# A change to a kernel

A Trainium2 kernel in raw Bass. Each change is traced through the code before it is run; then its result is given, and at the end why.

## The inputs

The reference program's inputs, by name, type and shape:

~~~text
dense_ctx: float32 [2048, 16]
ids: int32 [2048, 40]
tbl_0: float32 [125000, 64]
tbl_1: float32 [125000, 64]
tbl_2: float32 [125000, 64]
tbl_3: float32 [1000, 64]
tbl_4: float32 [1000, 64]
tbl_5: float32 [1250, 64]
tbl_6: float32 [1250, 64]
tbl_7: float32 [12500, 64]
tbl_8: float32 [1250, 64]
tbl_9: float32 [12500, 64]
tbl_10: float32 [1250, 64]
tbl_11: float32 [1250, 64]
tbl_12: float32 [1250, 64]
tbl_13: float32 [1250, 64]
tbl_14: float32 [1000, 64]
tbl_15: float32 [1000, 64]
tbl_16: float32 [12500, 64]
tbl_17: float32 [12500, 64]
tbl_18: float32 [12500, 64]
tbl_19: float32 [1000, 64]
tbl_20: float32 [1250, 64]
tbl_21: float32 [1250, 64]
tbl_22: float32 [12500, 64]
tbl_23: float32 [1250, 64]
tbl_24: float32 [1250, 64]
tbl_25: float32 [1000, 64]
tbl_26: float32 [12500, 64]
tbl_27: float32 [1250, 64]
tbl_28: float32 [1250, 64]
tbl_29: float32 [1000, 64]
tbl_30: float32 [1000, 64]
tbl_31: float32 [1000, 64]
tbl_32: float32 [1000, 64]
tbl_33: float32 [1000, 64]
tbl_34: float32 [1250, 64]
tbl_35: float32 [1250, 64]
tbl_36: float32 [1000, 64]
tbl_37: float32 [1000, 64]
tbl_38: float32 [1250, 64]
tbl_39: float32 [1000, 64]
W_top1: float32 [796, 512]
b_top1: float32 [512]
W_top2: float32 [512, 256]
b_top2: float32 [256]
W_top3: float32 [256, 1]
L0_rec_param: float32 [64, 780, 64]
~~~

## The kernel

This version passes the check below. Lines that stand in the diff are not repeated here, as marked.

~~~python
from contextlib import ExitStack
import concourse.bass as bass
from concourse import mybir
F32 = mybir.dt.float32
F32R = mybir.dt.float32r
I32 = mybir.dt.int32
ALU = mybir.AluOpType
ACT = mybir.ActivationFunctionType
P = 128
E = 64
FIELDS = 40
BATCH = 2048
DENSE = 16
H1, H2 = 512, 256
TILES = FIELDS // 2
NB = 512
CHUNKS = BATCH // NB
BT = NB // P
UNITS = [(m, k) for m in range(TILES) for k in range(m + 1)]
NU = len(UNITS)
# ... lines 21 to 86 stand in the diff
        def ps(name, shape):
# ... lines 88 to 127 stand in the diff
        transposed = sem("transposed")
        q_hi_ready = sem("q_hi_ready")
        q_ready = sem("q_ready")
# ... lines 131 to 437 stand in the diff
    from concourse.bass_utils import run_bass_kernel_spmd
    tables = [np.ascontiguousarray(inputs[f"tbl_{f}"]) for f in range(FIELDS)]
    ids = np.asarray(inputs["ids"]).reshape(CHUNKS, BT, P, FIELDS)
    idx = np.ascontiguousarray(ids.transpose(2, 0, 3, 1).reshape(P, CHUNKS * IDX))
    order = []
    for u, jj, half in BLOCKS:
# ... lines 444 to 450 stand in the diff
        t, r = z_row(b)
# ... lines 452 to 463 stand in the diff
        "w3c": np.ascontiguousarray(np.asarray(inputs["W_top3"]).reshape(H2 // P, P).T),
    }
    nc = bacc.Bacc("TRN2", target_bir_lowering=False, num_devices=1)
    def dram(name, a):
        return nc.dram_tensor(name, a.shape, mybir.dt.from_np(a.dtype), kind="ExternalInput").ap()
    table_aps = [dram(f"tbl_{f}", a) for f, a in enumerate(tables)]
    aps = {name: dram(name, a) for name, a in arrays.items()}
    out = nc.dram_tensor("y_out_dram", (1, BATCH), F32, kind="ExternalOutput").ap()
    bilinear_tower(nc, table_aps, aps["idx"], aps["dense_t"], aps["weights"], aps["w1z"], aps["b1c"], aps["w2p"],
                   aps["b2c"], aps["w3c"], out)
    arrays.update({f"tbl_{f}": a for f, a in enumerate(tables)})
    r = run_bass_kernel_spmd(nc, [arrays], core_ids=[0])
    return r.results[0]["y_out_dram"].reshape(BATCH, 1)
~~~

## The check

Each version is built for the chip and then run in the instruction-level simulator with its race detector on. The run must end, and the outputs must be finite and agree with the reference within bounds. A version can fail by a data race, a semaphore race, a deadlock, NaN or inf, wrong values, a read of memory that it has not written, or a refusal by the build. The simulator fills memory that was never written with NaN and refuses most reads of bytes that still belong to an earlier tile.

## Change 1, to the kernel above

~~~diff
--- before.py
+++ after.py
@@ -21,66 +21,79 @@
 BLOCKS = [(u, jj, k == m) for u, (m, k) in enumerate(UNITS) for jj in ((0, 1) if k < m else (1,))]
 NBLK = len(BLOCKS)
 BLOCKS_OF = [[b for b, (v, _, _) in enumerate(BLOCKS) if v == u] for u in range(NU)]
+ALL_UNITS = CHUNKS * NU
+ALL_TILES = CHUNKS * TILES
+LAST_ROW = NU - TILES
 IDX = FIELDS * BT
 PIECE = 10
 NPIECE = NBLK // PIECE
 PW = PIECE * P
-RAW_SLOTS, W_SLOTS = 2, 4
-G_SLOTS = 10
+RAW_SLOTS, W_SLOTS = 2, 3
+G_SLOTS = 8
 Q_SLOTS = 5
 T_SLOTS = 3
-PROD_SLOTS = 10
+PROD_SLOTS = 11
 LAG = 3
-ZB = 64
-ZT = -(-NBLK // ZB)
-DENSE_ROW = 16
-GROUPS = 4
-SUMS = 2 * GROUPS
-START = 1
+SUMS = 16
+COLS = 4
+GROUPS = NBLK // SUMS
+Z_FIRST = [0, 4, 8, 12, 16, 20, 23, 25]
+ZT = len(Z_FIRST) - 1
+Z_SLOTS = ZT + 2
+DENSE_TILE = 5
+DENSE_AT = (24, 56)
+DENSE_PART = 8
 HEAD_TILES = 4
-HEAD_PIECES = 3
-TOWER_AT = 15
-HEAD_GATHERS = 10
-POOL_FROM = 9
-LAST = NU - TILES
-LAST_BLOCK = BLOCKS_OF[LAST][0]
-HEAD_AT = [LAST + 6 + 3 * t for t in range(HEAD_TILES)]
-PREP_LEAD = 7
-SUB_DELAY = 2
+TOWER_ROW = 7
+KH1, KH2 = H1 // P, H2 // P
+STEPS = KH1 + KH2 + 1
 def pair(i, j):
     return i * FIELDS - i * (i + 1) // 2 + j - i - 1
-def z_row(b):
-    t, v = divmod(b, ZB)
-    return t, 32 * (v % GROUPS) + 2 * (v // GROUPS)
 def first_unit(m):
     return m * (m + 1) // 2
-def units_through_piece(n):
-    return BLOCKS[PIECE * (n + 1) - 1][0] + 1 if n >= 0 else 0
-def sums_before(u):
-    return -(-(BLOCKS_OF[u][-1] + 1) // SUMS) * SUMS if u >= 0 else 0
-def prep_unit(m):
-    assert HEAD_TILES ** 2 - (HEAD_TILES - 1) ** 2 >= PREP_LEAD
-    return max(first_unit(s) for s in range(m) if m * m - s * s >= PREP_LEAD)
-def prep_plan():
-    transposes, splits = {}, {}
-    for m in range(HEAD_TILES, TILES):
-        transposes.setdefault(prep_unit(m), []).append(m)
-        splits.setdefault(min(prep_unit(m) + SUB_DELAY, first_unit(m)), []).append(m)
-    return transposes, splits
-def pool_plan():
-    gather_time, lead, tower_time = 20, 10, 48
-    needed = {m: BLOCKS_OF[prep_unit(m)][0] for m in range(HEAD_TILES, TILES)}
-    needed.update({TILES + t: LAST_BLOCK + 2 * (u - LAST) for t, u in enumerate(HEAD_AT)})
-    needed.update({TILES + m: NBLK + tower_time + needed[m] for m in range(HEAD_TILES, HEAD_GATHERS)})
-    tasks, start = [], float("inf")
-    for m in reversed(range(HEAD_GATHERS, TILES + HEAD_GATHERS)):
-        start = min(needed[m], start) - gather_time
-        tasks.append((start - lead, "gather", m))
-    for n in range(HEAD_PIECES, NPIECE):
-        tasks.append((PIECE * (n - HEAD_PIECES) + 3, "split", n))
-    return [(kind, n) for _, kind, n in sorted(tasks)]
+def z_tile_of(g):
+    return max(t for t in range(ZT) if Z_FIRST[t] <= g)
+def z_row(b):
+    t = z_tile_of(b // SUMS)
+    v = b - Z_FIRST[t] * SUMS
+    return t, 32 * (v % COLS) + 2 * (v // COLS)
+def first_of_tile(tile):
+    c, m = divmod(tile, TILES)
+    return c * NU + first_unit(m)
+def prep_at(tile):
+    c, m = divmod(tile, TILES)
+    if c == 0 and m < HEAD_TILES + 1:
+        return first_unit(m)
+    if c == 0 and m < 10:
+        return first_unit(m) - 2
+    if m < HEAD_TILES:
+        return (c - 1) * NU + LAST_ROW + 6 + 3 * m
+    return c * NU + first_unit(m - 1) + 1
+def remainder_at(tile):
+    return min(prep_at(tile) + 2, first_of_tile(tile))
+def units_through_piece(piece):
+    c, n = divmod(piece, NPIECE)
+    return c * NU + BLOCKS[PIECE * (n + 1) - 1][0] + 1
+def group_at(group):
+    c, g = divmod(group, GROUPS)
+    return c * NU + BLOCKS[SUMS * g + SUMS - 1][0] + LAG
+def groups_before(unit):
+    c, u = divmod(unit, NU)
+    return c * GROUPS + BLOCKS_OF[u][-1] // SUMS + 1
+def step_units(c, s):
+    n = ZT if s < KH1 else KH1 if s < KH1 + KH2 else KH2
+    at = (c + 1) * NU + first_unit(TOWER_ROW + s) + 4
+    return [at + i // 2 for i in range(n)]
+BANK_ORDER = [key for _, key in sorted(
+    [(prep_at(t), ("tile", t)) for t in range(ALL_TILES)]
+    + [(step_units(c, s)[0], ("step", c * STEPS + s)) for c in range(CHUNKS - 1) for s in range(STEPS)])]
+TILES_AT = {}
+for _t in range(ALL_TILES):
+    TILES_AT.setdefault(prep_at(_t), []).append(_t)
+REMAINDERS_AT = {}
+for _t in range(ALL_TILES):
+    REMAINDERS_AT.setdefault(remainder_at(_t), []).append(_t)
 def bilinear_tower(nc, tables, idx, dense_t, weights, w1z, b1c, w2p, b2c, w3c, out):
-    prep_before, split_before = prep_plan()
     with ExitStack() as ctx:
         def sb(name, shape, dt=F32):
             return ctx.enter_context(nc.sbuf_tensor(name, shape, dt))
@@ -88,40 +101,37 @@
             return ctx.enter_context(nc.psum_tensor(name, shape, F32))
         def sem(name):
             return ctx.enter_context(nc.semaphore(name))
-        idx_now = sb("idx_now", [P, IDX], I32)
+        split_w = nc.dram_tensor("split_w", (E, NPIECE, 2, PW), F32).ap()
+        idx_all = sb("idx_all", [P, CHUNKS * IDX], I32)
         rows = sb("rows", [P, G_SLOTS, BT, 2 * E])
         e_t = sb("e_t", [P, TILES, NB])
         q_even = sb("q_even", [P, Q_SLOTS, NB], F32R)
         q_odd = sb("q_odd", [P, Q_SLOTS, NB], F32R)
-        w_raw = sb("w_raw", [P, RAW_SLOTS, PW])
-        w_hi = sb("w_hi", [P, W_SLOTS, PW], F32R)
-        w_lo = sb("w_lo", [P, W_SLOTS, PW], F32R)
+        w_split = sb("w_split", [P, W_SLOTS, 2, PW], F32R)
         prod = sb("prod", [P, PROD_SLOTS, 2, NB])
-        z_t = sb("z_t", [P, ZT, NB])
-        w1 = sb("w1", [P, ZT, H1])
-        w2 = sb("w2", [P, H1 // P, H2])
-        w3 = sb("w3", [P, H2 // P])
-        b1 = sb("b1", [P, H1 // P])
-        b2 = sb("b2", [P, H2 // P])
-        h1 = prod[:, 0:2, :, :].rearrange("p s a n -> p (s a) n")
-        h2 = prod[:, 2, :, :]
-        y = z_t[0:1, 0, :]
-        dense = sb("dense", [DENSE, NB])
+        z_t = sb("z_t", [P, Z_SLOTS, NB])
+        w1 = sb("w1", [P, ZT * H1])
+        w2 = sb("w2", [P, KH1, H2])
+        w3 = sb("w3", [P, KH2])
+        b1 = sb("b1", [P, KH1])
+        b2 = sb("b2", [P, KH2])
+        h1 = sb("h1", [P, KH1, NB])
+        h2 = sb("h2", [P, KH2, NB])
         ident = sb("ident", [P, P])
         strip = sb("strip", [P, 62])
-        place = sb("place", [DENSE, 32])
+        w_raw = w1[:, 0:RAW_SLOTS * PW].rearrange("p (s w) -> p s w", s=RAW_SLOTS)
+        y = h1[0:1, 0, :]
         t_ps = [ps(f"t_ps{i}", [P, 2, NB]) for i in range(T_SLOTS)]
         z_ps = ps("z_ps", [P, NB])
         tr_ps = ps("tr_ps", [P, NB])
         consts = sem("consts")
         strip_written = sem("strip_written")
-        idx_taken = sem("idx_taken")
-        first_idx_in = sem("first_idx_in")
         idx_in = sem("idx_in")
         mlp_in = sem("mlp_in")
-        slot_reused = sem("slot_reused")
         gathered = [sem(f"gathered{i}") for i in range(G_SLOTS)]
         raw_in = [sem(f"raw_in{i}") for i in range(RAW_SLOTS)]
+        w_saved = [sem(f"w_saved{i}") for i in range(W_SLOTS)]
+        w_in = [sem(f"w_in{i}") for i in range(W_SLOTS)]
         dense_in = sem("dense_in")
         w_hi_ready = sem("w_hi_ready")
         w_lo_ready = sem("w_lo_ready")
@@ -131,307 +141,293 @@
         t_ready = sem("t_ready")
         t_free = sem("t_free")
         summed = sem("summed")
-        dense_placed = sem("dense_placed")
         z_copied = sem("z_copied")
-        h1_ps = sem("h1_ps")
-        h1_ready = sem("h1_ready")
-        h2_ps = sem("h2_ps")
-        h2_ready = sem("h2_ready")
-        y_ps = sem("y_ps")
-        y_ready = sem("y_ready")
+        step_ps = sem("step_ps")
+        step_done = sem("step_done")
         y_out = sem("y_out")
         block = ctx.enter_context(nc.Block())
         @block.sync
         def _(sp):
-            def load_piece(c, n):
-                cols = weights[:, (n % NPIECE) * PW:(n % NPIECE + 1) * PW]
+            def load_raw(n):
+                cols = weights[:, n * PW:(n + 1) * PW]
                 for half in range(2):
                     sp.dma_start(w_raw[E * half:E * half + E, n % RAW_SLOTS, :], cols).then_inc(
                         raw_in[n % RAW_SLOTS], 16)
-            sp.dma_start(idx_now[:, :], idx[:, 0:IDX]).then_inc(first_idx_in, 16)
+            def save_split(n):
+                sp.dma_start(split_w[:, n, :, :], w_split[0:E, n % W_SLOTS, :, :].bitcast(F32)).then_inc(
+                    w_saved[n % W_SLOTS], 16)
+            def load_split(piece):
+                slot, n = piece % W_SLOTS, piece % NPIECE
+                for half in range(2):
+                    sp.dma_start(w_split[E * half:E * half + E, slot, :, :].bitcast(F32), split_w[:, n, :, :]).then_inc(
+                        w_in[slot], 16)
+            sp.dma_start(idx_all[:, :], idx).then_inc(idx_in, 16)
             for n in range(RAW_SLOTS):
-                load_piece(0, n)
-            with sp.Fori(0, CHUNKS) as c:
-                for n in range(RAW_SLOTS, NPIECE):
-                    sp.wait_ge(w_lo_ready, c * NPIECE + n - RAW_SLOTS + 1)
-                    load_piece(c, n)
-                    if n == TOWER_AT:
-                        with sp.If(c < 1):
-                            for dst, src in ((b1[:, :], b1c), (b2[:, :], b2c), (w3[:, :], w3c),
-                                             (w2[:, :, :], w2p), (w1[:, :, :], w1z)):
-                                sp.dma_start(dst, src).then_inc(mlp_in, 16)
-                with sp.If(c < CHUNKS - 1):
-                    for n in range(NPIECE, NPIECE + RAW_SLOTS):
-                        sp.wait_ge(w_lo_ready, c * NPIECE + n - RAW_SLOTS + 1)
-                        load_piece(c, n)
+                load_raw(n)
+            for n in range(NPIECE):
+                sp.wait_ge(w_lo_ready, n + 1)
+                if n + RAW_SLOTS < NPIECE:
+                    load_raw(n + RAW_SLOTS)
+                save_split(n)
+            for dst, src in ((b1[:, :], b1c), (b2[:, :], b2c), (w3[:, :], w3c), (w2[:, :, :], w2p), (w1[:, :], w1z)):
+                sp.dma_start(dst, src).then_inc(mlp_in, 16)
+            for n in range(NPIECE - W_SLOTS, NPIECE):
+                sp.wait_ge(w_saved[n % W_SLOTS], 16 * (n // W_SLOTS + 1))
+            for piece in range(NPIECE, CHUNKS * NPIECE):
+                sp.wait_ge(t_ready, units_through_piece(piece - W_SLOTS))
+                load_split(piece)
         @block.gpsimd
         def _(pool):
             nc.gpsimd.memset(ident[:, :], 0.0).then_inc(consts, 1)
-            nc.gpsimd.memset(place[:, :], 0.0).then_inc(consts, 1)
-            pool.wait_ge(consts, 2)
+            pool.wait_ge(consts, 1)
             nc.gpsimd.affine_select(out=ident[:, :], in_=ident[:, :], compare_op=ALU.not_equal, fill=1.0,
                                     base=0, pattern=[[-1, P]], channel_multiplier=1).then_inc(consts, 1)
-            nc.gpsimd.affine_select(out=place[:, :], in_=place[:, :], compare_op=ALU.not_equal, fill=1.0,
-                                    base=DENSE_ROW, pattern=[[-1, 32]], channel_multiplier=1).then_inc(consts, 1)
-            def gather(c, m, slot_taken):
-                slot = m % G_SLOTS
-                if slot_taken:
-                    pool.wait_ge(transposed, c * TILES + m - G_SLOTS + 1)
-                    pool.sem_inc(slot_reused, 1)
+            pool.wait_ge(idx_in, 16)
+            for tile in range(ALL_TILES):
+                c, m = divmod(tile, TILES)
+                slot = tile % G_SLOTS
+                if tile >= G_SLOTS:
+                    pool.wait_ge(transposed, tile - G_SLOTS + 1)
                 for f in range(2):
                     for t in range(BT):
-                        col = ((m % TILES) * 2 + f) * BT + t
+                        col = c * IDX + (m * 2 + f) * BT + t
                         nc.gpsimd.indirect_dma_start(
-                            out=rows[:, slot, t, E * f:E * f + E], out_offset=None, in_=tables[(m % TILES) * 2 + f],
-                            in_offset=bass.IndirectOffsetOnAxis(ap=idx_now[:, col:col + 1], axis=0),
+                            out=rows[:, slot, t, E * f:E * f + E], out_offset=None, in_=tables[m * 2 + f],
+                            in_offset=bass.IndirectOffsetOnAxis(ap=idx_all[:, col:col + 1], axis=0),
                         ).then_inc(gathered[slot], 16)
-            def split(c, n):
-                if n in (HEAD_PIECES, POOL_FROM):
-                    pool.wait_ge(w_lo_ready, c * NPIECE + n)
-                pool.wait_ge(w_hi_ready, c * NPIECE + n + 1)
-                nc.gpsimd.tensor_tensor(w_lo[:, n % W_SLOTS, :], w_raw[:, n % RAW_SLOTS, :],
-                                        w_hi[:, n % W_SLOTS, :].bitcast(F32), ALU.subtract).then_inc(w_lo_ready, 1)
-            plan = pool_plan()
-            turn = plan.index(("gather", TILES))
-            pool.wait_ge(first_idx_in, 16)
-            for m in range(HEAD_GATHERS):
-                gather(0, m, False)
-            with pool.Fori(0, CHUNKS) as c:
-                for at, (kind, n) in enumerate(plan):
-                    if at == turn:
-                        with pool.If(c < CHUNKS - 1):
-                            for slot in range(G_SLOTS):
-                                pool.wait_ge(gathered[slot], (c + 1) * (TILES // G_SLOTS) * 2 * BT * 16)
-                            following = nc.s_assert_within(c + 1, 1, CHUNKS - 1)
-                            pool.dma_start(idx_now[:, :], idx[:, bass.ds(following * IDX, IDX)]).then_inc(
-                                idx_in, 16)
-                            pool.wait_ge(idx_in, (c + 1) * 16)
-                            pool.sem_inc(idx_taken, 1)
-                    if kind == "split" and n < POOL_FROM:
-                        with pool.If(c > 0):
-                            split(c, n)
-                    elif kind == "split":
-                        split(c, n)
-                    elif n < TILES:
-                        gather(c, n, n >= G_SLOTS)
-                    else:
-                        with pool.If(c < CHUNKS - 1):
-                            gather(c, n, True)
         @block.scalar
         def _(act):
-            def round_weights(c, n, slot_taken):
-                act.wait_ge(raw_in[n % RAW_SLOTS], (c * (NPIECE // RAW_SLOTS) + n // RAW_SLOTS + 1) * 32)
-                if slot_taken:
-                    act.wait_ge(t_ready, START + c * NU + units_through_piece(n - W_SLOTS))
-                nc.scalar.activation(w_hi[:, n % W_SLOTS, :], w_raw[:, n % RAW_SLOTS, :],
+            def round_weights(n):
+                slot = n % W_SLOTS
+                act.wait_ge(raw_in[n % RAW_SLOTS], 32 * (n // RAW_SLOTS + 1))
+                if n >= W_SLOTS:
+                    act.wait_ge(t_ready, units_through_piece(n - W_SLOTS))
+                    act.wait_ge(w_saved[slot], 16 * (n // W_SLOTS))
+                nc.scalar.activation(w_split[:, slot, 0, :], w_raw[:, n % RAW_SLOTS, :],
                                      ACT.Copy).then_inc(w_hi_ready, 1)
-            def prepare(c, m, slot_taken):
-                act.wait_ge(transposed, c * TILES + m + 1)
-                if m >= TILES:
-                    act.wait_ge(t_free, c * NU + (LAST + m - TILES) + 1 + T_SLOTS)
-                tile, slot = m % TILES, m % Q_SLOTS
-                nc.scalar.activation(e_t[:, tile, :], tr_ps[:, :], ACT.Copy)
-                if slot_taken:
-                    act.wait_ge(t_ready, START + c * NU + first_unit(m - Q_SLOTS + 1))
+            def prepare(tile):
+                c, m = divmod(tile, TILES)
+                slot = tile % Q_SLOTS
+                act.wait_ge(transposed, tile + 1)
+                if c > 0:
+                    act.wait_ge(t_free, (c - 1) * NU + LAST_ROW + m + 1)
+                nc.scalar.activation(e_t[:, m, :], tr_ps[:, :], ACT.Copy)
+                if tile >= Q_SLOTS:
+                    act.wait_ge(t_ready, first_of_tile(tile - Q_SLOTS + 1))
                 nc.scalar.activation(q_even[0:E, slot, :], tr_ps[0:E, :], ACT.Copy)
                 nc.scalar.activation(q_odd[E:P, slot, :], tr_ps[E:P, :], ACT.Copy).then_inc(q_hi_ready, 1)
             def copy_z(c, t):
-                if t < ZT - 1:
-                    act.wait_ge(summed, START + c * NBLK + (t + 1) * ZB)
+                slot = (c * ZT + t) % Z_SLOTS
+                act.wait_ge(summed, c * GROUPS + Z_FIRST[t + 1])
+                nc.scalar.activation(z_t[:, slot, :], z_ps[:, :], ACT.Copy).then_inc(z_copied, 1)
+                if t == DENSE_TILE:
+                    act.wait_ge(z_copied, c * ZT + t + 1)
+                    for part, row in enumerate(DENSE_AT):
+                        act.dma_start(z_t[row:row + DENSE_PART, slot, :],
+                                      dense_t[DENSE_PART * part:DENSE_PART * part + DENSE_PART,
+                                              c * NB:c * NB + NB]).then_inc(dense_in, 16)
+            def finish_step(c, s, src):
+                act.wait_ge(step_ps, c * STEPS + s + 1)
+                if s < KH1:
+                    if s == 0 and c > 0:
+                        act.wait_ge(y_out, 16 * c)
+                    nc.scalar.activation(h1[:, s, :], src, ACT.Relu, bias=b1[:, s:s + 1]).then_inc(step_done, 1)
+                elif s < KH1 + KH2:
+                    h = s - KH1
+                    nc.scalar.activation(h2[:, h, :], src, ACT.Relu, bias=b2[:, h:h + 1]).then_inc(step_done, 1)
                 else:
-                    act.wait_ge(dense_placed, START + c + 1)
-                nc.scalar.activation(z_t[:, t, :], z_ps[:, :], ACT.Copy).then_inc(z_copied, 1)
-            def tower(c):
-                act.wait_ge(mlp_in, 5 * 16)
-                for h in range(H1 // P):
-                    act.wait_ge(h1_ps, c * (H1 // P) + h + 1)
-                    nc.scalar.activation(h1[:, h, :], t_ps[h // 2][:, h % 2, :], ACT.Relu,
-                                         bias=b1[:, h:h + 1]).then_inc(h1_ready, 1)
-                for h in range(H2 // P):
-                    act.wait_ge(h2_ps, c * (H2 // P) + h + 1)
-                    nc.scalar.activation(h2[:, h, :], t_ps[2][:, h, :], ACT.Relu,
-                                         bias=b2[:, h:h + 1]).then_inc(h2_ready, 1)
-                act.wait_ge(y_ps, c + 1)
-                nc.scalar.activation(y, t_ps[2][0:1, 0, :], ACT.Copy).then_inc(y_ready, 1)
-                act.wait_ge(y_ready, START + c + 1)
-                act.dma_start(out[:, bass.ds(c * NB, NB)], y).then_inc(y_out, 16)
-                act.wait_ge(y_out, (c + 1) * 16)
-            act.sem_inc(z_copied, START)
-            act.sem_inc(y_ready, START)
-            for n in range(HEAD_PIECES):
-                round_weights(0, n, False)
-            prepare(0, 0, False)
-            with act.Fori(0, CHUNKS) as c:
-                act.wait_ge(dense_placed, START + c)
-                act.dma_start(dense[:, :], dense_t[:, bass.ds(c * NB, NB)]).then_inc(dense_in, 16)
-                for u, (m, k) in enumerate(UNITS):
-                    if k == 0 and 0 < m < HEAD_TILES:
-                        with act.If(c < 1):
-                            prepare(c, m, False)
-                    for tile in prep_before.get(u, ()):
-                        prepare(c, tile, tile >= Q_SLOTS)
-                    if u in HEAD_AT:
-                        with act.If(c < CHUNKS - 1):
-                            prepare(c, TILES + HEAD_AT.index(u), True)
+                    nc.scalar.activation(y, src[0:1, :], ACT.Copy).then_inc(step_done, 1)
+                    act.wait_ge(step_done, (c + 1) * STEPS)
+                    act.dma_start(out[:, c * NB:c * NB + NB], y).then_inc(y_out, 16)
+            for n in range(W_SLOTS - 1):
+                round_weights(n)
+            mlp_waited = False
+            for unit in range(ALL_UNITS + LAG + 1):
+                c, u = divmod(unit, NU)
+                for tile in TILES_AT.get(unit, ()):
+                    prepare(tile)
+                if c == 0:
                     for b in BLOCKS_OF[u]:
-                        if b % PIECE == 0:
-                            n = b // PIECE + HEAD_PIECES
-                            if n < NPIECE:
-                                round_weights(c, n, True)
-                            elif n < NPIECE + HEAD_PIECES - 1:
-                                with act.If(c < CHUNKS - 1):
-                                    round_weights(c, n, True)
-                    for b in BLOCKS_OF[max(u - LAG - 1, 0)]:
-                        if u > LAG and b % ZB == ZB - 1:
-                            copy_z(c, b // ZB)
-                copy_z(c, ZT - 1)
-                with act.If(c < CHUNKS - 1):
-                    round_weights(c, NPIECE + HEAD_PIECES - 1, True)
-                tower(c)
+                        if b % PIECE == 0 and b // PIECE + W_SLOTS - 1 < NPIECE:
+                            round_weights(b // PIECE + W_SLOTS - 1)
+                elif c < CHUNKS:
+                    if not mlp_waited:
+                        act.wait_ge(mlp_in, 5 * 16)
+                        mlp_waited = True
+                    for s in range(STEPS):
+                        if step_units(c - 1, s)[-1] == unit:
+                            finish_step(c - 1, s, tr_ps[:, :])
+                for done in (c - 1, c):
+                    for t in range(ZT):
+                        if 0 <= done < CHUNKS and group_at(done * GROUPS + Z_FIRST[t + 1] - 1) == unit:
+                            if (done, t) != (CHUNKS - 1, ZT - 1):
+                                copy_z(done, t)
+            c = CHUNKS - 1
+            copy_z(c, ZT - 1)
+            for s in range(KH1):
+                finish_step(c, s, tr_ps[:, :] if s == 0 else t_ps[(s - 1) // 2][:, (s - 1) % 2, :])
+            for s in range(KH1, KH1 + KH2):
+                finish_step(c, s, t_ps[2][:, s - KH1, :])
+            finish_step(c, STEPS - 1, t_ps[1][:, 1, :])
+            act.wait_ge(y_out, 16 * CHUNKS)
         @block.vector
         def _(dve):
-            dve.sem_inc(t_free, T_SLOTS)
             nc.vector.memset(strip[:, :], 0.0).then_inc(strip_written, 1)
             dve.wait_ge(strip_written, 1)
             nc.vector.memset(strip[0:E, 30:31], 1.0).then_inc(strip_written, 1)
             nc.vector.memset(strip[E:P, 31:32], 1.0).then_inc(strip_written, 1)
-            def remainders(c, m):
-                tile, slot = m % TILES, m % Q_SLOTS
-                dve.wait_ge(q_hi_ready, c * TILES + m + 1)
-                nc.vector.tensor_tensor(q_even[E:P, slot, :], e_t[0:E, tile, :],
+            def remainders(tile):
+                m, slot = tile % TILES, tile % Q_SLOTS
+                dve.wait_ge(q_hi_ready, tile + 1)
+                nc.vector.tensor_tensor(q_even[E:P, slot, :], e_t[0:E, m, :],
                                         q_even[0:E, slot, :].bitcast(F32), ALU.subtract)
-                nc.vector.tensor_tensor(q_odd[0:E, slot, :], e_t[E:P, tile, :],
+                nc.vector.tensor_tensor(q_odd[0:E, slot, :], e_t[E:P, m, :],
                                         q_odd[E:P, slot, :].bitcast(F32), ALU.subtract).then_inc(q_ready, 1)
-            def split(c, n):
-                dve.wait_ge(w_hi_ready, c * NPIECE + n + 1)
-                nc.vector.tensor_tensor(w_lo[:, n % W_SLOTS, :], w_raw[:, n % RAW_SLOTS, :],
-                                        w_hi[:, n % W_SLOTS, :].bitcast(F32), ALU.subtract).then_inc(w_lo_ready, 1)
-            for n in range(HEAD_PIECES):
-                split(0, n)
-            remainders(0, 0)
-            with dve.Fori(0, CHUNKS) as c:
-                for u, (m, k) in enumerate(UNITS):
-                    if k == 0 and 0 < m < HEAD_TILES:
-                        with dve.If(c < 1):
-                            remainders(c, m)
-                    for tile in split_before.get(u, ()):
-                        remainders(c, tile)
+            def split(n):
+                slot = n % W_SLOTS
+                dve.wait_ge(w_hi_ready, n + 1)
+                nc.vector.tensor_tensor(w_split[:, slot, 1, :], w_raw[:, n % RAW_SLOTS, :],
+                                        w_split[:, slot, 0, :].bitcast(F32), ALU.subtract).then_inc(w_lo_ready, 1)
+            for n in range(W_SLOTS - 1):
+                split(n)
+            for unit in range(ALL_UNITS):
+                c, u = divmod(unit, NU)
+                m, k = UNITS[u]
+                for tile in REMAINDERS_AT.get(unit, ()):
+                    remainders(tile)
+                if c == 0:
                     for b in BLOCKS_OF[u]:
-                        n = b // PIECE + HEAD_PIECES
-                        if b % PIECE == PIECE - 2 and n < POOL_FROM:
-                            with dve.If(c < 1):
-                                split(c, n)
-                    dve.wait_ge(t_ready, START + c * NU + u + 1)
-                    dve.wait_ge(summed, START + c * NBLK + sums_before(u - PROD_SLOTS))
-                    dst, src = prod[:, u % PROD_SLOTS, :, :], t_ps[u % T_SLOTS]
-                    if k < m:
-                        nc.vector.tensor_tensor(dst, src[:, :, :],
-                                                e_t[:, k, :].unsqueeze(1).broadcast_to([P, 2, NB]),
-                                                ALU.mult).then_inc(t_free, 1)
-                    else:
-                        nc.vector.tensor_tensor(dst[0:E, 1, :], src[0:E, 1, :], e_t[0:E, k, :],
-                                                ALU.mult).then_inc(t_free, 1)
-                with dve.If(c < CHUNKS - 1):
-                    dve.wait_ge(w_lo_ready, (c + 1) * NPIECE)
-                    for n in range(NPIECE, NPIECE + HEAD_PIECES - 1):
-                        split(c, n)
-                    for m in range(TILES, TILES + HEAD_TILES):
-                        remainders(c, m)
-                    split(c, NPIECE + HEAD_PIECES - 1)
+                        if b % PIECE == 5 and b // PIECE + W_SLOTS - 1 < NPIECE:
+                            split(b // PIECE + W_SLOTS - 1)
+                dve.wait_ge(t_ready, unit + 1)
+                if unit >= PROD_SLOTS:
+                    dve.wait_ge(summed, groups_before(unit - PROD_SLOTS))
+                dst, src = prod[:, unit % PROD_SLOTS, :, :], t_ps[unit % T_SLOTS]
+                if k < m:
+                    nc.vector.tensor_tensor(dst, src[:, :, :], e_t[:, k, :].unsqueeze(1).broadcast_to([P, 2, NB]),
+                                            ALU.mult).then_inc(t_free, 1)
+                else:
+                    nc.vector.tensor_tensor(dst[:, 1, :], src[:, 1, :], e_t[:, k, :],
+                                            ALU.mult).then_inc(t_free, 1)
         @block.tensor
         def _(pe):
-            for s in (t_ready, summed, dense_placed):
-                pe.sem_inc(s, START)
-            pe.wait_ge(consts, 4)
+            pe.wait_ge(consts, 2)
             pe.wait_ge(strip_written, 3)
-            def transpose_tile(c, m, ps_taken):
-                slot = m % G_SLOTS
-                pe.wait_ge(gathered[slot], (c * (TILES // G_SLOTS) + m // G_SLOTS + 1) * 2 * BT * 16)
-                if ps_taken:
-                    pe.wait_ge(q_hi_ready, c * TILES + m)
+            def wait_bank(key):
+                at = BANK_ORDER.index(key)
+                if at > 0:
+                    kind, i = BANK_ORDER[at - 1]
+                    pe.wait_ge(q_hi_ready if kind == "tile" else step_done,
+                               i + 1)
+            def transpose_tile(tile):
+                slot = tile % G_SLOTS
+                pe.wait_ge(gathered[slot], (tile // G_SLOTS + 1) * 2 * BT * 16)
+                wait_bank(("tile", tile))
                 for t in range(BT):
                     last = nc.tensor.transpose(tr_ps[:, P * t:P * t + P], rows[:, slot, t, :], ident[:, :])
                 last.then_inc(transposed, 1)
-            def bilinear(c, u):
+            def bilinear(unit):
+                c, u = divmod(unit, NU)
                 m, k = UNITS[u]
                 if k == 0:
                     pe.wait_ge(q_ready, c * TILES + m + 1)
-                pe.wait_ge(t_free, c * NU + u + 1)
-                if u == 2:
-                    pe.wait_ge(y_ready, START + c)
+                if unit >= T_SLOTS:
+                    pe.wait_ge(t_free, unit - T_SLOTS + 1)
                 for b in BLOCKS_OF[u]:
-                    _, jj, _ = BLOCKS[b]
+                    jj = BLOCKS[b][1]
                     n, o = b // PIECE, b % PIECE * P
+                    piece = c * NPIECE + n
+                    slot = piece % W_SLOTS
                     if b % PIECE == 0:
-                        pe.wait_ge(w_lo_ready, c * NPIECE + n + 1)
-                    q = (q_even, q_odd)[jj][:, m % Q_SLOTS, :]
-                    dst = t_ps[u % T_SLOTS][:, jj, :]
-                    nc.tensor.matmul(dst, w_hi[:, n % W_SLOTS, o:o + P], q, start=True, stop=False)
-                    last = nc.tensor.matmul(dst, w_lo[:, n % W_SLOTS, o:o + P], q, start=False, stop=True)
+                        if c == 0:
+                            pe.wait_ge(w_lo_ready, n + 1)
+                        else:
+                            loads = sum(p % W_SLOTS == slot for p in range(NPIECE, piece + 1))
+                            pe.wait_ge(w_in[slot], 32 * loads)
+                    q = (q_even, q_odd)[jj][:, (c * TILES + m) % Q_SLOTS, :]
+                    dst = t_ps[unit % T_SLOTS][:, jj, :]
+                    nc.tensor.matmul(dst, w_split[:, slot, 0, o:o + P], q, start=True, stop=False)
+                    last = nc.tensor.matmul(dst, w_split[:, slot, 1, o:o + P], q, start=False, stop=True)
                 last.then_inc(t_ready, 1)
-            def sum_group(c, first):
-                group = list(range(first, first + SUMS))
-                if BLOCKS[first][2]:
-                    group[:2] = first + 1, first
-                if first % ZB == 0:
-                    pe.wait_ge(z_copied, START + c * ZT + first // ZB)
-                pe.wait_ge(t_free, c * NU + BLOCKS[first + SUMS - 1][0] + 1 + T_SLOTS)
-                for b in group:
-                    last = sum_halves(b)
-                last.then_inc(summed, SUMS)
-            def sum_halves(b):
-                u, jj, half = BLOCKS[b]
-                t, v = divmod(b, ZB)
-                g, r = v % GROUPS, v // GROUPS
-                last_block = min(NBLK, (t + 1) * ZB) - 1
-                K = E if half else P
-                dense_follows = t == ZT - 1 and g == 0
-                return nc.tensor.matmul(z_ps[32 * g:32 * g + 32, :], strip[0:K, 30 - 2 * r:62 - 2 * r],
-                                        prod[0:K, u % PROD_SLOTS, jj, :], start=r == 0,
-                                        stop=b > last_block - GROUPS and not dense_follows)
-            def tower(c):
-                nc.tensor.matmul(z_ps[0:32, :], place[:, :], dense[:, :], start=False, stop=True).then_inc(
-                    dense_placed, 1)
-                for t in range(ZT):
-                    pe.wait_ge(z_copied, START + c * ZT + t + 1)
-                    for h in range(H1 // P):
-                        last = nc.tensor.matmul(t_ps[h // 2][:, h % 2, :], w1[:, t, P * h:P * h + P], z_t[:, t, :],
-                                                start=t == 0, stop=t == ZT - 1)
-                        if t == ZT - 1:
-                            last.then_inc(h1_ps, 1)
-                for k in range(H1 // P):
-                    pe.wait_ge(h1_ready, c * (H1 // P) + k + 1)
-                    for h in range(H2 // P):
-                        last = nc.tensor.matmul(t_ps[2][:, h, :], w2[:, k, P * h:P * h + P], h1[:, k, :],
-                                                start=k == 0, stop=k == H1 // P - 1)
-                        if k == H1 // P - 1:
-                            last.then_inc(h2_ps, 1)
-                for k in range(H2 // P):
-                    pe.wait_ge(h2_ready, c * (H2 // P) + k + 1)
-                    last = nc.tensor.matmul(t_ps[2][0:1, 0, :], w3[:, k:k + 1], h2[:, k, :],
-                                            start=k == 0, stop=k == H2 // P - 1)
-                last.then_inc(y_ps, 1)
-            transpose_tile(0, 0, False)
-            with pe.Fori(0, CHUNKS) as c:
-                done = 0
-                for u, (m, k) in enumerate(UNITS):
-                    if k == 0 and 0 < m < HEAD_TILES:
-                        with pe.If(c < 1):
-                            transpose_tile(c, m, True)
-                    for tile in prep_before.get(u, ()):
-                        transpose_tile(c, tile, True)
-                    if u in HEAD_AT:
-                        with pe.If(c < CHUNKS - 1):
-                            transpose_tile(c, TILES + HEAD_AT.index(u), True)
-                    bilinear(c, u)
-                    while done < NBLK and BLOCKS[done + SUMS - 1][0] <= u - LAG:
-                        sum_group(c, done)
-                        done += SUMS
-                pe.wait_ge(mlp_in, 5 * 16)
-                pe.wait_ge(dense_in, (c + 1) * 16)
-                for b in range(done, NBLK, SUMS):
-                    sum_group(c, b)
-                tower(c)
+            def sum_group(group):
+                c, g = divmod(group, GROUPS)
+                t = z_tile_of(g)
+                if g == Z_FIRST[t] and c * ZT + t > 0:
+                    pe.wait_ge(z_copied, c * ZT + t)
+                pe.wait_ge(t_free, group_at(group) - LAG + 1)
+                for b in range(SUMS * g, SUMS * g + SUMS):
+                    u, jj, _ = BLOCKS[b]
+                    v = b - Z_FIRST[t] * SUMS
+                    col, r = v % COLS, v // COLS
+                    last = nc.tensor.matmul(z_ps[32 * col:32 * col + 32, :], strip[:, 30 - 2 * r:62 - 2 * r],
+                                            prod[:, (c * NU + u) % PROD_SLOTS, jj, :], start=r == 0,
+                                            stop=b + COLS >= Z_FIRST[t + 1] * SUMS)
+                last.then_inc(summed, 1)
+            def layer1(c, h, t, dst):
+                return nc.tensor.matmul(dst, w1[:, t * H1 + P * h:t * H1 + P * h + P],
+                                        z_t[:, (c * ZT + t) % Z_SLOTS, :], start=t == 0, stop=t == ZT - 1)
+            def layer2(h, k, dst):
+                return nc.tensor.matmul(dst, w2[:, k, P * h:P * h + P], h1[:, k, :], start=k == 0, stop=k == KH1 - 1)
+            def layer3(k, dst):
+                return nc.tensor.matmul(dst, w3[:, k:k + 1], h2[:, k, :], start=k == 0, stop=k == KH2 - 1)
+            def tower_matmul(c, s, i):
+                if i == 0:
+                    wait_bank(("step", c * STEPS + s))
+                    if s == 0:
+                        pe.wait_ge(mlp_in, 5 * 16)
+                        pe.wait_ge(z_copied, (c + 1) * ZT)
+                        pe.wait_ge(dense_in, (c + 1) * 32)
+                if s < KH1:
+                    mm, n = layer1(c, s, i, tr_ps[:, :]), ZT
+                elif s < KH1 + KH2:
+                    mm, n = layer2(s - KH1, i, tr_ps[:, :]), KH1
+                else:
+                    mm, n = layer3(i, tr_ps[0:1, :]), KH2
+                if i == n - 1:
+                    mm.then_inc(step_ps, 1)
+            group = 0
+            for unit in range(ALL_UNITS):
+                c = unit // NU
+                for tile in TILES_AT.get(unit, ()):
+                    transpose_tile(tile)
+                if c > 0:
+                    for s in range(STEPS):
+                        for i, at in enumerate(step_units(c - 1, s)):
+                            if at == unit:
+                                tower_matmul(c - 1, s, i)
+                bilinear(unit)
+                while group < CHUNKS * GROUPS and group_at(group) <= unit:
+                    sum_group(group)
+                    group += 1
+            c = CHUNKS - 1
+            banks = [tr_ps[:, :]] + [t_ps[(s - 1) // 2][:, (s - 1) % 2, :] for s in range(1, KH1)]
+            wait_bank_tile = ALL_TILES
+            pe.wait_ge(q_hi_ready, wait_bank_tile)
+            pe.wait_ge(step_done, c * STEPS)
+            pe.wait_ge(z_copied, c * ZT + ZT - 1)
+            pe.wait_ge(dense_in, (c + 1) * 32)
+            for t in range(ZT - 1):
+                layer1(c, 0, t, banks[0])
+            while group < CHUNKS * GROUPS:
+                sum_group(group)
+                group += 1
+            pe.wait_ge(t_free, ALL_UNITS)
+            for s in range(1, KH1):
+                for t in range(ZT - 1):
+                    layer1(c, s, t, banks[s])
+            pe.wait_ge(z_copied, (c + 1) * ZT)
+            for s in range(KH1):
+                layer1(c, s, ZT - 1, banks[s]).then_inc(step_ps, 1)
+            for k in range(KH1):
+                pe.wait_ge(step_done, c * STEPS + k + 1)
+                for h in range(KH2):
+                    last = layer2(h, k, t_ps[2][:, h, :])
+                    if k == KH1 - 1:
+                        last.then_inc(step_ps, 1)
+            for k in range(KH2):
+                pe.wait_ge(step_done, c * STEPS + KH1 + k + 1)
+                last = layer3(k, t_ps[1][0:1, 1, :])
+            last.then_inc(step_ps, 1)
 def kernel(**inputs):
     import numpy as np
     import concourse.bacc as bacc
@@ -444,7 +440,9 @@
         m, k = UNITS[u]
         j = 2 * m + jj
         order += [pair(2 * k, j), pair(2 * k, j) if half else pair(2 * k + 1, j)]
-    weights = np.ascontiguousarray(np.asarray(inputs["L0_rec_param"])[:, order, :].reshape(E, NBLK * P))
+    weights = np.asarray(inputs["L0_rec_param"])[:, order, :].reshape(E, NBLK, 2, E)
+    weights[:, [b for b, (_, _, half) in enumerate(BLOCKS) if half], 1, :] = 0
+    weights = np.ascontiguousarray(weights.reshape(E, NBLK * P))
     w_top1 = np.asarray(inputs["W_top1"])
     w1z = np.zeros((ZT, P, H1), w_top1.dtype)
     for b, (u, jj, half) in enumerate(BLOCKS):
@@ -452,12 +450,14 @@
         w1z[t, r] = w_top1[order[2 * b]]
         if not half:
             w1z[t, r + 1] = w_top1[order[2 * b + 1]]
-    w1z[ZT - 1, DENSE_ROW:DENSE_ROW + DENSE] = w_top1[FIELDS * (FIELDS - 1) // 2:]
+    w_dense = w_top1[FIELDS * (FIELDS - 1) // 2:]
+    for part, row in enumerate(DENSE_AT):
+        w1z[DENSE_TILE, row:row + DENSE_PART] = w_dense[DENSE_PART * part:DENSE_PART * part + DENSE_PART]
     arrays = {
         "idx": idx,
         "dense_t": np.ascontiguousarray(np.asarray(inputs["dense_ctx"]).T),
         "weights": weights,
-        "w1z": np.ascontiguousarray(w1z.transpose(1, 0, 2)),
+        "w1z": np.ascontiguousarray(w1z.transpose(1, 0, 2).reshape(P, ZT * H1)),
         "b1c": np.ascontiguousarray(np.asarray(inputs["b_top1"]).reshape(H1 // P, P).T),
         "w2p": np.ascontiguousarray(np.asarray(inputs["W_top2"]).reshape(H1 // P, P, H2).transpose(1, 0, 2)),
         "b2c": np.ascontiguousarray(np.asarray(inputs["b_top2"]).reshape(H2 // P, P).T),
~~~

### Trace

1. Hunks in order.
(a) Constants and schedule helpers: W_SLOTS 4→3, G_SLOTS 10→8, PROD_SLOTS 10→11; z tiles now come from `Z_FIRST`, with `prep_at`, `group_at`, `step_units` and `BANK_ORDER` new.
(b) Buffers: `idx_all`, `w_split`, `z_t` with 9 slots, own `h1`/`h2`, `w_raw` aliased onto `w1`, DRAM `split_w`.
(c) SP: saves each split piece to DRAM and reloads it for chunks 1–3.
(d) Pool: 80 unrolled gathers, no splits.
(e) ACT, DVE, PE: unrolled over 840 units; the tower of chunk c−1 runs inside chunk c through `tr_ps`.
(f) Host: diagonal second halves zeroed; dense rows sit in z tile 5.

2. Shapes. Row m has 2m+1 blocks, so NU=210, NBLK=400, NPIECE=40, PW=1280, GROUPS=25, ZT=7. SBUF bytes per partition: 2560+16384+40960+20480+30720+45056+18432+14336+4096+32+8192+4096+512+248 = 206104, against about 208 KiB usable (SBUF page). It fits, with about 6,700 left. PSUM: six banks in `t_ps`, plus `z_ps` and `tr_ps`, is eight. `w_raw` takes 2560 of the 3584 words of `w1`.

3. z layout. Tiles 0–4 hold 64 blocks, so r reaches 15 and the strip slice starts at 0. Tile 5 holds 48: r≤11, rows 0–23 of each quadrant, leaving 24–31 and 56–63 free for `DENSE_AT`. `start=r == 0` covers four separate quadrants, each a zero region of its own by the PSUM page. Strip matmuls write all 32 rows, so unused rows are zeros, not NaN. The diagonal now multiplies all 128 rows; host line `weights[:, [...], 1, :] = 0` makes the lower half zero and `w1z` has a zero row there. Values agree.

4. Weights in chunk 0. Does `round_weights(3)` overwrite slot 0 early? It waits `t_ready` ≥ units_through_piece(0)=7 and `w_saved[0]` ≥ 16. ACT meets it at unit 6 (blocks 9 and 10), after `prepare(3)`; PE `bilinear(6)` needs only q_ready 4 and w_lo_ready 2, both available. Piece 2: rounded at unit 0, split at block 5 (unit 3), used at block 20 (unit 12). Last: n=39 is rounded at block 370, split at 375, used at 390. `load_raw(n + RAW_SLOTS)` follows `w_lo_ready` n+1, so the raw slot is free.

5. Weights afterwards. SP waits `w_saved` for n=37,38,39, counts 13, 13 and 14 per slot: every save, piece 0 included, has landed before a reload. Piece 40 (slot 1) waits for units through piece 37. PE waits `32 * loads`; the next load of that slot is issued only after those matmuls, so both halves are fully counted. The `w1` load follows w_lo_ready 40, when no reader of `w_raw` remains. The reload writes through `.bitcast(F32)`, so no cast on the SP queue arises; the bytes are the rounded ones saved. The Trainium skill does not say whether a builder wants float32r operands produced by a compute engine.

6. Embedding tiles. Tile 20 is prepared at unit 196 and waits `t_free` ≥ 191, past unit 190, the last reader of `e_t[:, 0]`. Tile 24 at 217 waits 195. q slot: tile 24 waits t_ready ≥ first_of_tile(20)=210, so tile 19's units are finished. Gather of tile 8 waits transposed ≥ 1. Each closes.

7. Does sharing `tr_ps` break? In chunks 1–3 tiles fall at relative units 29, 37, 46, 56, 67, 79, 92 and steps at 32–35, 40–43, 49–52, 59–62, 70–71, 82–83, 95. No tie, so BANK_ORDER matches PE's program order. The step at 70 waits only on q_hi_ready of the tile at 67, yet it reads h1; the tile at 56 waited step_done of step 2 and the tile at 67 step 3, so all four are done. Step 6 likewise follows the tile at 92, which waited for step 5.

8. Can `prod` deadlock? DVE at unit V+11 needs the group of V summed; PE sums it after `bilinear` of (last unit of the group)+3. Group 0 spans units 0–9, so PE must reach unit 12 while DVE stands at unit 11. `bilinear(12)` is k=2 of row 4, so no q_ready wait; it needs t_free ≥ 10 and w_lo_ready 3, both passed. In chunk 1 unit 222 needs piece 42, whose load waits t_ready 210. Other groups span at most 8 further units: V=18 ends at 26, V=27 at 35. PE then needs at most unit V+11, and DVE runs its remainders of V+11 before its `summed` wait. ACT's waits at a unit rest on PE work of that unit or earlier. No cycle.

9. z slots. copy_z(1,2) reuses slot 0 at relative unit 105; chunk 0's layer 1 ends at 62, and `summed` comes from PE afterwards. copy_z(1,0) and (1,1) take slots 7 and 8. Dense DMAs are issued after z_copied of that tile, on the same rows, and PE waits 32 per chunk; chunk 1's pair starts only after PE has passed chunk 0's wait. A new z tile waits `z_copied` c·7+t, so ACT and PE do not meet in that bank.

10. h1, h2, y. `y` is h1[0:1,0,:], written at step 6 after step_ps of both layer-2 steps. The next chunk's step 0 waits y_out 16c. h2 is rewritten only after step_ps of layer 3. Closed.

11. Tail. group_at(98)=834, group_at(99)=842, so one group remains after unit 839. PE waits q_hi_ready 80, step_done 21, z_copied 27, dense_in 128, then layer 1 into `tr_ps`; group 99; t_free 840 before the `t_ps` banks are taken. ACT reaches copy_z(3,6) on summed 100, PE waits 28. step_ps rises 22–25, 26–27, 28; ACT reads matching banks. While ACT reads t_ps[2] half 0, PE may write half 1, a different bank; layer 3 writes t_ps[1] half 1, which no one holds. y_out reaches 64.

12. Operands. DVE remainders start both inputs at the same partition (0/0, 64/64), so the vector page's two-quadrant hang does not apply. ACT and DVE read `tr_ps` and `t_ps` with one PSUM input. `ident` needs consts 2 and strip needs 3 increments, matching the PE waits. Indices: `col = c * IDX + (m * 2 + f) * BT + t` matches the host transpose.

13. Weighing: no ordering gap, cycle or wrong index was found. The riskiest new access is the reload of `w_split` from `split_w`; it is closed by the `w_saved` loop, `sp.wait_ge(t_ready, units_through_piece(piece - W_SLOTS))` and PE's `w_in` wait. What remains is a builder rule on float32r or the default DRAM kind, which no printed line shows. The forecast is that the version passes.

Verdict before the run: it passes the check (chance of passing: 84 in 100).

### Result

The version passed the check. It also gave the right result on a Trainium2 chip.

## Why change 1 passed

A near version was refused by the build:

~~~text
ValueError: only gpsimd can initiate dmas that cast (dtypes that differ, or float32r to float32r), but attempted to cast in_=AP(tensor=SBTensorHandle(name='w_split', shape=VecI64([128, 3, 2, 1280]), dtype=dt.float32r, base_partition=0, manual_sbuf_range=None, manual_base_name=None, donated_from=None), offset=0, ap=[[7680, 64], [1280, 2], [1, 1280]], const_val=None, runtime_checks=(), dep_tracking_offset=None) to out=AP(tensor=DRamTensorHandle(name='split_w', shape=VecI64([64, 40, 2, 1280]), dtype=dt.float32r, base_partition=0, manual_sbuf_range=None, manual_base_name=None, donated_from=None), offset=0, ap=[[102400, 64], [1280, 2], [1, 1280]], const_val=None, runtime_checks=(), dep_tracking_o [cut]
~~~

From that version to this one:

~~~diff
--- before.py
+++ after.py
@@ -102,5 +102,5 @@
         def sem(name):
             return ctx.enter_context(nc.semaphore(name))
-        split_w = nc.dram_tensor("split_w", (E, NPIECE, 2, PW), F32R).ap()
+        split_w = nc.dram_tensor("split_w", (E, NPIECE, 2, PW), F32).ap()
         idx_all = sb("idx_all", [P, CHUNKS * IDX], I32)
         rows = sb("rows", [P, G_SLOTS, BT, 2 * E])
@@ -155,10 +155,10 @@
                         raw_in[n % RAW_SLOTS], 16)
             def save_split(n):
-                sp.dma_start(split_w[:, n, :, :], w_split[0:E, n % W_SLOTS, :, :]).then_inc(
+                sp.dma_start(split_w[:, n, :, :], w_split[0:E, n % W_SLOTS, :, :].bitcast(F32)).then_inc(
                     w_saved[n % W_SLOTS], 16)
             def load_split(piece):
                 slot, n = piece % W_SLOTS, piece % NPIECE
                 for half in range(2):
-                    sp.dma_start(w_split[E * half:E * half + E, slot, :, :], split_w[:, n, :, :]).then_inc(
+                    sp.dma_start(w_split[E * half:E * half + E, slot, :, :].bitcast(F32), split_w[:, n, :, :]).then_inc(
                         w_in[slot], 16)
             sp.dma_start(idx_all[:, :], idx).then_inc(idx_in, 16)
~~~

The riskiest new path is the DRAM round trip of the split weights: `save_split` writes each piece to `split_w`, and `load_split` brings it back in chunks 1–3. Both DMAs are issued by SP while `w_split` is `F32R`.

The deciding rule is in the message: "only gpsimd can initiate dmas that cast (dtypes that differ, or float32r to float32r)". The Trainium skill's page "DMA: Bandwidth & Descriptors" agrees: a float32r source is read as float32, so a float32r destination always casts, and casting is for GpSimd only.

The near version declared `split_w` as `F32R` and passed the bare `w_split` view, so the save was float32r to float32r. The message names this pair, source step `[7680, 64]` and destination step `[102400, 64]`. The reload had the same form and would likely be refused too (not run). Here `split_w` is `F32` and both SBUF views carry `.bitcast(F32)`, so each DMA is a float32 copy that keeps the rounded bytes.

Ordering holds separately. SP waits on `w_saved` at 13, 13 and 14 saves for slots 1, 2 and 0 before any reload. `sp.wait_ge(t_ready, units_through_piece(piece - W_SLOTS))` protects the slot's old readers. PE waits `32 * loads` for both halves.

The trace in hindsight. The forecast was right. Step 5 decided it: it saw that the reload "writes through `.bitcast(F32)`, so no cast on the SP queue arises" and closed the ordering with the `w_saved` and `w_in` counts. One number is false. Step 1(e) says "ACT, DVE, PE: unrolled over 840 units", but ACT runs `range(ALL_UNITS + LAG + 1)`, which is 844; DVE and PE run 840. Step 4 also says that `bilinear(6)` "needs only q_ready 4 and w_lo_ready 2"; it also waits `pe.wait_ge(t_free, unit - T_SLOTS + 1)`, here 4, which DVE meets after units 0 to 3, so the step's conclusion stands. The recounted SBUF total of 206104 bytes, group spans, bank order and tail counts hold. The result settles the doubts left in steps 5 and 13: matmul operands in `w_split` filled by DMA and a `dram_tensor` without `kind` both build, and the chip gave the right result.

To carry over. When a change moves float32r data through DRAM on an SP DMA, check the dtype of both operands as the DMA sees them: float32r to float32r counts as a cast, which only GpSimd may issue, while float32 views on both sides make a plain copy. Then check that every save has landed before the first reload.
